# A change to a kernel

A Trainium2 kernel in Tile for eight cores. Each change is traced through the code before it is run; then its result is given, and at the end why.

## The inputs

From the reference program:

~~~python
kernel_name = 'mk_prb_d1_jaxref_r8_cf0fcd'
_drawn_inputs = setup_float32
def setup_float32(seed: int=0):
    np.random.seed(seed)
    _w = jnp.asarray
    def _L0_attn_setup():
        import jax, jax.numpy as jnp
        import numpy as np
        N_HEAD = 16
        NEG_INF = jnp.finfo(jnp.float32).min
        key = jax.random.key(0)
        k1, k2, k3, k4 = jax.random.split(key, 4)
        B, T, C = (4, 256, 128)
        x = jax.random.normal(k1, (B, T, C), dtype=jnp.float32)
        w_attn = jax.random.normal(k2, (C, 3 * C), dtype=jnp.float32) * C ** (-0.5)
        w_proj = jax.random.normal(k3, (C, C), dtype=jnp.float32) * C ** (-0.5)
        decay_raw = jax.random.normal(k4, (N_HEAD,), dtype=jnp.float32)
        return {'x': x, 'w_attn': w_attn, 'w_proj': w_proj, 'decay_raw': decay_raw}
    _L0_attn_in = _L0_attn_setup()
    def _L0_ffn_setup():
        import jax, jax.numpy as jnp
        import numpy as np
        B, T, D = (2, 256, 128)
        E, DFF, TOPK = (8, 512, 2)
        TEMPERATURE = 1.0
        key = jax.random.key(0)
        k_x, k_w1, k_w2, k_r = jax.random.split(key, 4)
        x = jax.random.normal(k_x, (B, T, D), dtype=jnp.float32)
        W1 = jax.random.normal(k_w1, (E, DFF, D), dtype=jnp.float32) * 0.02
        W2 = jax.random.normal(k_w2, (E, D, DFF), dtype=jnp.float32) * 0.02
        Wr = jax.random.normal(k_r, (E, D), dtype=jnp.float32) * 0.02
        return {'x': x, 'W1': W1, 'W2': W2, 'Wr': Wr}
    _L0_ffn_in = _L0_ffn_setup()
    _d = {'L0_attn_x': _L0_attn_in['x'], 'L0_attn_w_attn': _L0_attn_in['w_attn'], 'L0_attn_w_proj': _L0_attn_in['w_proj'], 'L0_attn_decay_raw': _L0_attn_in['decay_raw'], 'L0_ffn_W1': _L0_ffn_in['W1'], 'L0_ffn_W2': _L0_ffn_in['W2'], 'L0_ffn_Wr': _L0_ffn_in['Wr']}
    _x0 = _d['L0_attn_x']
    _d['L0_attn_x'] = jax.random.normal(jax.random.fold_in(jax.random.key(0), 1), (8, 512, 128), dtype=_x0.dtype)
    del _x0
    return _d
def setup_float32(seed=0):
    import zlib
    import numpy as np
    out = dict(_drawn_inputs(seed))
    spreads = {}
    factors = {}
    for name, (base, spread) in spreads.items():
        noise = np.random.default_rng([zlib.crc32(name.encode()), seed]).standard_normal(out[name].shape)
        drawn = base * np.exp(spread * noise) if base else spread * noise
        out[name] = jnp.asarray(drawn.astype(out[name].dtype))
    for name, factor in factors.items():
        out[name] = (out[name] * factor).astype(out[name].dtype)
    return out
def setup_inputs():
    return {k: jnp.asarray(v).astype(jnp.bfloat16) for k, v in setup_float32(0).items()}
~~~

## The kernel

This version passes the check below.

~~~python
from contextlib import ExitStack
import concourse.bass as bass
import concourse.tile as tile
from concourse import mybir
from concourse.libnrt import PhysicalAddress, get_dma_mask_from_physical, logical_to_physical_core_id
from concourse.masks import make_identity
F32 = mybir.dt.float32
BF16 = mybir.dt.bfloat16
ACT = mybir.ActivationFunctionType
ALU = mybir.AluOpType
AX = mybir.AxisListType
GROUP = [list(range(8))]
POOL, DVE, ACTE, PE = mybir.EngineType.Pool, mybir.EngineType.DVE, mybir.EngineType.Activation, mybir.EngineType.PE
CAP = 112
def input_shard_spec():
    all8 = ("core_a", "core_b", "hbm")
    return {
        "L0_attn_x": (all8, None, None),
        "L0_ffn_W1": (all8, None, None),
        "L0_ffn_W2": (all8, None, None),
        "L0_attn_decay_raw": (all8,),
    }
def kernel(tc, ins, outs):
    nc = tc.nc
    x_d, wa_d, wp_d = ins["L0_attn_x"], ins["L0_attn_w_attn"], ins["L0_attn_w_proj"]
    dec_d, w1_d, w2_d, wr_d = ins["L0_attn_decay_raw"], ins["L0_ffn_W1"], ins["L0_ffn_W2"], ins["L0_ffn_Wr"]
    out_d = outs[0]
    SCALE = float(8 ** -0.5)
    with tc.sbuf_pool(name="const", bufs=1) as cp, \
         tc.sbuf_pool(name="work", bufs=3) as wk, \
         tc.psum_pool(name="big", bufs=2) as pbig, \
         tc.psum_pool(name="acc", bufs=2) as pacc, \
         tc.psum_pool(name="yps", bufs=1) as pyp, \
         tc.tile_pool(name="dram", bufs=1, space=bass.MemoryType.DRAM) as dp, \
         tc.manual_schedule(engines={POOL, DVE, ACTE, PE}):
        nc.scalar.preload_act_table_set("natural_log_exp_and_others")
        x = cp.tile([128, 4, 128], BF16, name="x")
        nc.sync.dma_start(out=x[:], in_=x_d[0].rearrange("(p t) d -> p t d", t=4))
        dec = cp.tile([128, 2], BF16, name="dec")
        nc.scalar.dma_start(out=dec[:], in_=dec_d[:].unsqueeze(0).to_broadcast([128, 2]))
        wa = cp.tile([128, 384], BF16, name="wa")
        nc.sync.dma_start(out=wa[:], in_=wa_d[:, :])
        w1 = cp.tile([128, 4, 128], BF16, name="w1")
        nc.sync.dma_start(out=w1[:], in_=w1_d[0].rearrange("(t p) d -> p t d", p=128))
        w2 = cp.tile([128, 512], BF16, name="w2")
        nc.sync.dma_start(out=w2[:], in_=w2_d[0])
        wr = cp.tile([8, 128], BF16, name="wr")
        nc.sync.dma_start(out=wr[:], in_=wr_d[:, :])
        wp = cp.tile([128, 128], BF16, name="wp")
        nc.sync.dma_start(out=wp[:], in_=wp_d[:, :])
        zero = cp.tile([128, 512], BF16, name="zero")
        nc.gpsimd.memset(zero[:], 0.0)
        ypt = [pyp.tile([128, 512], F32, name=f"yp{i}") for i in range(2)]
        yp = [y[:, 0:288].rearrange("p (a h d) -> p a h d", a=2, h=16) for y in ypt]
        def warm(n):
            for _ in range(n):
                nc.tensor.matmul(ypt[1][:, 288:512], zero[:, 0:128], zero[:, 0:224], start=True, stop=True)
        warm(16)
        dist = cp.tile([128, 512], F32, name="dist")
        nc.gpsimd.iota(dist[:], pattern=[[1, 512]], base=0, channel_multiplier=-1,
                       allow_small_or_imprecise_dtypes=True)
        ident = cp.tile([128, 128], BF16, name="ident")
        make_identity(nc, ident[:])
        hmask = cp.tile([128, 16], F32, name="hmask")
        nc.gpsimd.memset(hmask[:], 1.0)
        nc.gpsimd.affine_select(out=hmask[:], in_=hmask[:], compare_op=ALU.is_ge, fill=0.0, base=0,
                                pattern=[[-8, 16]], channel_multiplier=1)
        nc.gpsimd.affine_select(out=hmask[:], in_=hmask[:], compare_op=ALU.is_ge, fill=0.0, base=7,
                                pattern=[[8, 16]], channel_multiplier=-1)
        ones = cp.tile([128, 128], BF16, name="ones")
        nc.gpsimd.memset(ones[:], 1.0)
        tri = cp.tile([128, 128], BF16, name="tri")
        nc.gpsimd.affine_select(out=tri[:], in_=ones[:], compare_op=ALU.is_ge, fill=0.0, base=0,
                                pattern=[[1, 128]], channel_multiplier=-1)
        va = cp.tile([128, 4, 16, 9], BF16, name="va")
        nc.gpsimd.memset(va[:], 1.0)
        iot = cp.tile([128, 8, CAP], BF16, name="iot")
        nc.gpsimd.iota(iot[:], pattern=[[0, 8], [1, CAP]], base=1, channel_multiplier=0, allow_small_or_imprecise_dtypes=True)
        iop = cp.tile([128, 1], F32, name="iop")
        nc.gpsimd.iota(iop[:], pattern=[[0, 1]], base=1, channel_multiplier=1, allow_small_or_imprecise_dtypes=True)
        nc.vector.tensor_scalar(dist[:], dist[:], 0.0, None, op0=ALU.max)
        lg = cp.tile([128, 512], F32, name="lg")
        nc.scalar.activation(lg[:], dist[:], ACT.Ln, bias=1.0)
        sp = cp.tile([128, 2], F32, name="sp")
        sp2 = cp.tile([128, 2], F32, name="sp2")
        sp3 = cp.tile([128, 2], F32, name="sp3")
        dcy = cp.tile([128, 2], F32, name="dcy")
        tmine = [cp.tile([128, 512], BF16, name=f"tmine{j}") for j in range(2)]
        toep = [cp.tile([128, 8, 512], BF16, name=f"toep{j}") for j in range(2)]
        wmine = cp.tile([128, 1024], BF16, name="wmine")
        wall = cp.tile([128, 8, 1024], BF16, name="wall")
        every = cp.tile([128, 8, 512], BF16, name="every")
        st = cp.tile([128, 4, 6], F32, name="st")
        mv = cp.tile([128, 4, 2], F32, name="mv")
        ve = cp.tile([128, 4], F32, name="ve")
        lnv = cp.tile([128, 4], F32, name="lnv")
        rstd = cp.tile([128, 4], F32, name="rstd")
        xn = cp.tile([128, 4, 128], BF16, name="xn")
        for i in range(2):
            for t in (2 * i, 2 * i + 1):
                nc.vector.bn_stats(st[:, t, :], x[:, t, :])
            for t in (2 * i, 2 * i + 1):
                nc.vector.bn_aggr(mv[:, t, :], st[:, t, :])
            hs = slice(2 * i, 2 * i + 2)
            nc.vector.tensor_scalar(ve[:, hs], mv[:, hs, 1], 1e-5, None, op0=ALU.add)
            nc.scalar.activation(lnv[:, hs], ve[:, hs], ACT.Ln)
            nc.scalar.activation(rstd[:, hs], lnv[:, hs], ACT.Exp, scale=-0.5)
        nc.vector.scalar_tensor_tensor(sp[:], dec[:], -1.0, dec[:], op0=ALU.mult, op1=ALU.min)
        nc.scalar.activation(sp2[:], sp[:], ACT.Exp)
        nc.scalar.activation(sp3[:], sp2[:], ACT.Ln, bias=1.0)
        for t in range(4):
            nc.vector.tensor_scalar(xn[:, t, :], x[:, t, :], mv[:, t, 0:1], rstd[:, t:t + 1],
                                    op0=ALU.subtract, op1=ALU.mult)
        nc.vector.scalar_tensor_tensor(dcy[:], dec[:], 0.0, sp3[:], op0=ALU.max, op1=ALU.add)
        def decay_table(j):
            u = wk.tile([128, 512], F32, name="u")
            nc.scalar.activation(u[:], lg[:], ACT.Ln, bias=1.0, scale=dcy[:, j:j + 1])
            nc.scalar.activation(tmine[j][:], u[:], ACT.Exp, scale=-1.0)
            nc.gpsimd.affine_select(out=tmine[j][:, 0:128], in_=tmine[j][:, 0:128],
                                    compare_op=ALU.is_ge, fill=0.0, base=0,
                                    pattern=[[1, 128]], channel_multiplier=-1)
        comm = ExitStack()
        cc = comm.enter_context(tc.collective(replica_groups=GROUP, shared_outs=[toep[0][:], toep[1][:], wall[:]], sems=3))
        inc = []
        def share(dst, src):
            inc.append(cc.remote_dma_broadcast_einops(dst[:], src[:], remote_sem=cc.sems[len(inc)], repeat="R p f -> S p R f"))
        decay_table(0)
        share(toep[0], tmine[0])
        decay_table(1)
        share(toep[1], tmine[1])
        pt = pacc.tile([128, 1024], BF16, name="acc")
        for f in range(4):
            nc.tensor.transpose(pt[:, f * 128:(f + 1) * 128], w1[:, f, :], ident[:])
        for f in range(4):
            nc.tensor.transpose(pt[:, 512 + f * 128:512 + (f + 1) * 128], w2[:, f * 128:(f + 1) * 128], ident[:])
        wrT = cp.tile([128, 8], BF16, name="wrT")
        pw = pbig.tile([128, 8], BF16, name="big")
        nc.tensor.transpose(pw[:], wr[:], ident[0:8, 0:8])
        nc.scalar.copy(wrT[:], pw[:])
        warm(6)
        pxt = pacc.tile([128, 512], BF16, name="acc")
        for t in range(4):
            nc.tensor.transpose(pxt[:, t * 128:(t + 1) * 128], xn[:, t, :], ident[:])
        xnT = cp.tile([128, 512], BF16, name="xnT")
        nc.vector.tensor_copy(xnT[:].rearrange("d (p t) -> d t p", t=4), pxt[:].rearrange("d (t p) -> d t p", t=4))
        xnT4 = xnT[:].rearrange("d (p t) -> d t p", t=4)
        warm(4)
        psk = pbig.tile([128, 512], F32, name="big")
        psq = pbig.tile([128, 512], F32, name="big")
        nc.tensor.matmul(psk[:], wa[:, 128:256], xnT[:], start=True, stop=True)
        nc.tensor.matmul(psq[:], wa[:, 0:128], xnT[:], start=True, stop=True)
        kT = cp.tile([128, 512], BF16, name="kT")
        nc.vector.tensor_copy(kT[:], psk[:])
        qT = cp.tile([128, 512], BF16, name="qT")
        nc.scalar.copy(qT[:], psq[:])
        lgt = cp.tile([128, 4, 8], F32, name="lgt")
        plg = pacc.tile([128, 4, 8], F32, name="acc")
        for t in range(4):
            nc.tensor.matmul(plg[:, t, :], xnT4[:, t, :], wrT[:], start=True, stop=True)
        nc.scalar.copy(lgt[:], plg[:])
        nc.scalar.copy(wmine[:], pt[:])
        share(wall, wmine)
        nc.gpsimd.memset(every[:], 0.0)
        warm(4)
        heads = [2 * i + j for j in range(2) for i in range(8)]
        km = {}
        def mask_k(n, m=1):
            for h in heads[n:n + m]:
                km[h] = cp.tile([128, 512], BF16, name=f"km{h}")
                nc.vector.tensor_scalar(km[h][:], kT[:], hmask[:, h:h + 1], None, op0=ALU.mult)
        mask_k(0, 2)
        SH = {}
        e_of, p_of = {}, {}
        def score(q, n):
            hs = heads[4 * q:4 * q + 4]
            s = pbig.tile([128, 2, 512], F32, name="big")
            if n < 4:
                for jj in range(2):
                    h = hs[2 * (n // 2) + jj]
                    if n % 2 == 0:
                        nc.tensor.matmul(s[:, jj, :], km[h][:, 0:128], qT[:], start=True, stop=True)
                    else:
                        nc.tensor.matmul(s[:, jj, 0:384], km[h][:, 128:256], qT[:, 128:512], start=True, stop=True)
                        nc.tensor.matmul(s[:, jj, 384:512], km[h][:, 384:512], qT[:, 384:512], start=True, stop=True)
            else:
                for jj in range(4):
                    nc.tensor.matmul(s[:, jj // 2, (jj % 2) * 256:(jj % 2) * 256 + 256], km[hs[jj]][:, 256:384],
                                     qT[:, 256:512], start=True, stop=True)
            e = wk.tile([128, 2, 512], BF16, name="e", bufs=12)
            nc.scalar.activation(e[:], s[:], ACT.Exp, scale=SCALE)
            e_of[q, n] = e
        def weigh(q, n, eng=None):
            eng = eng or (nc.gpsimd if (q, n) in on_pool else nc.vector)
            tp = toep[q // 2]
            e = e_of[q, n]
            p = wk.tile([128, 2, 512], BF16, name="p", bufs=12)
            p_of[q, n] = p
            i0 = 4 * (q % 2) + 2 * (n // 2)
            if n == 4:
                i0 = 4 * (q % 2)
                eng.tensor_tensor(p[:].rearrange("p a (b c) -> p (a b) c", b=2), e[:].rearrange("p a (b c) -> p (a b) c", b=2),
                                        tp[:, i0:i0 + 4, 0:256], op=ALU.mult)
            elif n % 2 == 0:
                eng.tensor_tensor(p[:], e[:], tp[:, i0:i0 + 2, :], op=ALU.mult)
            else:
                eng.tensor_tensor(p[:, :, 0:384], e[:, :, 0:384], tp[:, i0:i0 + 2, 0:384], op=ALU.mult)
                eng.tensor_tensor(p[:, :, 384:512], e[:, :, 384:512], tp[:, i0:i0 + 2, 0:128], op=ALU.mult)
        def attend(q, i):
            h = heads[4 * q + i]
            pa, pb, pc = p_of[q, 2 * (i // 2)], p_of[q, 2 * (i // 2) + 1], p_of[q, 4]
            jj = i % 2
            for qt in range(4):
                for ki in range(qt + 1):
                    d = (qt - ki) * 128
                    if ki == 0:
                        lt = pa[:, jj, d:d + 128]
                    elif ki == 1:
                        lt = pb[:, jj, d:d + 128]
                    elif ki == 2:
                        lt = pc[:, i // 2, (i % 2) * 256 + d:(i % 2) * 256 + d + 128]
                    else:
                        lt = pb[:, jj, 384:512]
                    nc.tensor.matmul(yp[qt // 2][:, qt % 2, h, :], lt, va[:, ki, h, :], start=(ki == 0), stop=(ki == qt))
        def v_proj():
            pv = pacc.tile([128, 4, 128], F32, name="acc")
            for t in range(4):
                nc.tensor.matmul(pv[:, t, :], xnT[:, t * 128:(t + 1) * 128], wa[:, 256:384], start=True, stop=True)
            nc.vector.tensor_copy(va[:, :, :, 0:8], pv[:].rearrange("p t (h d) -> p t h d", h=16))
        mk = cp.tile([128, 4, 8], BF16, name="mk")
        gate = cp.tile([128, 4, 8], BF16, name="gate")
        posm = cp.tile([128, 4, 8], BF16, name="posm")
        G = [cp.tile([128, 8, CAP], BF16, name=f"G{t}") for t in range(4)]
        GT = cp.tile([128, 4, 8, 128], BF16, name="GT")
        posb = cp.tile([128, 4, 8, 128], BF16, name="posb")
        xg = [cp.tile([128, 8, CAP], BF16, name=f"xg{q}") for q in range(2)]
        gsl = cp.tile([128, 2, 8], F32, name="gsl")
        pos_d = dp.tile([32, 128], BF16, name="pos_d")
        def route_top2():
            m8 = cp.tile([128, 4, 8], F32, name="m8")
            for t in range(4):
                nc.vector.max(m8[:, t, :], lgt[:, t, :])
            el = cp.tile([128, 4, 8], F32, name="el")
            nc.vector.tensor_tensor(mk[:], lgt[:], m8[:, :, 1:2].to_broadcast([128, 4, 8]), op=ALU.is_ge)
            nc.vector.tensor_tensor(el[:], lgt[:], m8[:, :, 0:1].to_broadcast([128, 4, 8]), op=ALU.subtract)
            SH["el"] = el
        def route_pos():
            pp = pacc.tile([128, 2, 2, 8], F32, name="acc")
            nc.tensor.matmul(pp[:].rearrange("p q t e -> p (q t e)"), tri[:], mk[:].rearrange("p t e -> p (t e)"), start=True, stop=False)
            nc.tensor.matmul(pp[:, :, 1, :], ones[:], mk[:].rearrange("p (q t) e -> p q t e", q=2)[:, :, 0, :], start=False, stop=True)
            nc.vector.tensor_tensor(posm[:], pp[:].rearrange("p q t e -> p (q t) e"), mk[:], op=ALU.mult)
            ptp = pacc.tile([32, 128], BF16, name="acc")
            nc.tensor.transpose(ptp[:], posm[:].rearrange("p t e -> p (t e)"), ident[:])
            pst = cp.tile([32, 128], BF16, name="pst")
            nc.vector.tensor_copy(pst[:], ptp[:])
            nc.sync.dma_start(out=pos_d[:], in_=pst[:])
            nc.sync.dma_start(out=posb[0:CAP].rearrange("p t e k -> p (t e k)"),
                              in_=pos_d[:].rearrange("a b -> (a b)").unsqueeze(0).to_broadcast([CAP, 4096]))
        def route_gate():
            el = SH["el"]
            ee = cp.tile([128, 4, 8], F32, name="ee")
            nc.scalar.activation(ee[:], el[:], ACT.Exp)
            nc.vector.tensor_tensor(ee[:], ee[:], mk[:], op=ALU.mult)
            gs = cp.tile([128, 4], F32, name="gs")
            nc.vector.reduce_sum(gs[:], ee[:], axis=AX.X)
            gr = cp.tile([128, 4], F32, name="gr")
            nc.vector.reciprocal(gr[:], gs[:])
            nc.vector.tensor_tensor(gate[:], ee[:], gr[:].unsqueeze(2).to_broadcast([128, 4, 8]), op=ALU.mult)
        pose = [cp.tile([128, 8, CAP], BF16, name=f"pose{t}") for t in range(4)]
        def spread(t):
            nc.gpsimd.tensor_copy(pose[t][:], posm[:, t, :].unsqueeze(2).to_broadcast([128, 8, CAP]))
        def make_g(t):
            nc.vector.tensor_tensor(G[t][:], iot[:], pose[t][:], op=ALU.is_equal)
        def make_gt(t):
            nc.vector.tensor_scalar(GT[0:CAP, t], posb[0:CAP, t], iop[0:CAP, 0:1], None, op0=ALU.is_equal)
        def gather(q, half):
            pg = pacc.tile([128, 4, CAP], F32, name="acc")
            for k in range(2):
                t = 2 * q + k
                nc.tensor.matmul(pg[:], xn[:, t, :], G[t][:, 4 * half:4 * half + 4, :], start=(k == 0), stop=(k == 1))
            nc.vector.tensor_copy(xg[q][:, 4 * half:4 * half + 4, :], pg[:])
        def slot_gates():
            pgs = pacc.tile([CAP, 2, 8], F32, name="acc")
            for q in range(2):
                for e in range(8):
                    for k in range(2):
                        t = 2 * q + k
                        nc.tensor.matmul(pgs[:, q, e:e + 1], G[t][:, e, :], gate[:, t, e:e + 1], start=(k == 0), stop=(k == 1))
            nc.vector.tensor_copy(gsl[0:CAP], pgs[:])
        steps = [(q, n) for q in range(4) for n in range(5)]
        on_pool = {(1, 0), (1, 2), (2, 0), (2, 2), (3, 0)}
        M = lambda n: (lambda: mask_k(n))
        W = lambda q, n: (lambda: weigh(q, n))
        plan = {
            0: [M(2), M(3), v_proj, route_top2, M(4), route_pos, M(5), M(6)],
            1: [M(7), route_gate, W(0, 0), lambda: [spread(t) for t in range(4)]],
            2: [W(0, 1)],
            3: [W(0, 2), lambda: make_g(0)],
            4: [W(0, 3), lambda: make_g(1), M(8)],
            5: [W(0, 4), M(9), lambda: make_g(2)],
            6: [W(1, 0), lambda: cc.wait_inc(cc.sems[1], inc[1], acquire=[toep[1][:]]), M(10), lambda: make_g(3)],
            7: [W(1, 1), M(11)],
            8: [W(1, 2), M(12)],
            9: [W(1, 3), M(13)],
            10: [W(1, 4), M(14), lambda: gather(0, 0)],
            11: [W(2, 0), M(15), lambda: gather(0, 1)],
            12: [W(2, 1)],
            13: [W(2, 2), lambda: cc.wait_inc(cc.sems[2], inc[2], acquire=[wall[:]])],
            14: [W(2, 3), lambda: gather(1, 0)],
            15: [W(2, 4), lambda: gather(1, 1)],
            16: [W(3, 0)],
            17: [W(3, 1), slot_gates],
            18: [W(3, 2)],
            19: [W(3, 3), W(3, 4)],
        }
        cc.wait_inc(cc.sems[0], inc[0], acquire=[toep[0][:]])
        for i, (q, n) in enumerate(steps):
            score(q, n)
            for f in plan.get(i, []):
                f()
            if i >= 7 and (i - 7) % 5 < 4:
                attend((i - 7) // 5, (i - 7) % 5)
        comm.close()
        units = [(q, i) for q in range(2) for i in range(4)]
        h_of, y_of = {}, {}
        def up(u):
            q, i = units[u]
            ph = pbig.tile([128, 2, 512], F32, name="big")
            for k in range(2):
                e = 2 * i + k
                for f in range(4):
                    nc.tensor.matmul(ph[:, k, f * CAP:(f + 1) * CAP], wall[:, e, f * 128:(f + 1) * 128], xg[q][:, e, :], start=True, stop=True)
            ht = wk.tile([128, 2, 4 * CAP], BF16, name="ht")
            nc.scalar.activation(ht[:], ph[:, :, 0:4 * CAP], ACT.Silu)
            h_of[u] = ht
        def down(u):
            q, i = units[u]
            py = pacc.tile([128, 2, 128], F32, name="acc")
            for k in range(2):
                e = 2 * i + k
                for f in range(4):
                    nc.tensor.matmul(py[0:CAP, k, :], h_of[u][:, k, f * CAP:(f + 1) * CAP],
                                     wall[:, e, 512 + f * 128:512 + (f + 1) * 128], start=(f == 0), stop=(f == 3))
            ys = wk.tile([128, 2, 128], BF16, name="ys")
            nc.vector.tensor_tensor(ys[0:CAP], py[0:CAP], gsl[0:CAP, q, 2 * i:2 * i + 2].unsqueeze(2).to_broadcast([CAP, 2, 128]), op=ALU.mult)
            y_of[u] = ys
        up(0)
        attend(2, 3)
        for i in range(4):
            attend(3, i)
        up(1)
        for t in range(2):
            make_gt(t)
        yn = cp.tile([128, 4, 16, 8], BF16, name="yn")
        rl = cp.tile([128, 4, 16], F32, name="rl")
        for i in range(2):
            nc.vector.reciprocal(rl[:, 2 * i:2 * i + 2, :], yp[i][:, :, :, 8])
            for k in range(2):
                t = 2 * i + k
                nc.vector.tensor_tensor(yn[:, t], yp[i][:, k, :, 0:8], rl[:, t, :].unsqueeze(2).to_broadcast([128, 16, 8]), op=ALU.mult)
        down(0)
        pyt = pacc.tile([128, 512], BF16, name="acc")
        for t in range(4):
            nc.tensor.transpose(pyt[:, t * 128:(t + 1) * 128], yn[:, t].rearrange("p h d -> p (h d)"), ident[:])
        ynT = cp.tile([128, 512], BF16, name="ynT")
        nc.vector.tensor_copy(ynT[:], pyt[:])
        pf = pyp.tile([128, 4, 128], F32, name="yp0")
        nc.tensor.matmul(pf[:].rearrange("p t d -> p (t d)"), ident[:], x[:].rearrange("p t d -> p (t d)"), start=True, stop=False, skip_group_check=True)
        up(2)
        down(1)
        for t in range(4):
            nc.tensor.matmul(pf[:, t, :], ynT[:].rearrange("c (p t) -> c t p", t=4)[:, t, :], wp[:], start=False, stop=False, skip_group_check=True)
        def combine(u):
            q, i = units[u]
            for k in range(2):
                e = 2 * i + k
                for t in (2 * q, 2 * q + 1):
                    nc.tensor.matmul(pf[:, t, :], GT[0:CAP, t, e, :], y_of[u][0:CAP, k, :], start=False, stop=(e == 7), skip_group_check=True)
        combine(0)
        for t in range(2, 4):
            make_gt(t)
        for u in range(2, 8):
            if u + 1 < 8:
                up(u + 1)
            down(u)
            combine(u - 1)
        combine(7)
        omine = cp.tile([128, 4, 128], BF16, name="omine")
        nc.vector.tensor_copy(omine[:], pf[:])
        with tc.collective(replica_groups=GROUP, shared_outs=[every[:]], sems=1) as cc:
            for arm in tc.SwitchCoreId([mybir.EngineType.Pool]):
                rank = arm.logical % 8
                base = arm.logical - rank
                phys = [logical_to_physical_core_id(base % 128 + r, arm.node_id_4 & 1, trn_type="TRN2") for r in range(8)]
                masks = [get_dma_mask_from_physical(phys[r], phys[0]) for r in range(8)]
                if rank:
                    to = PhysicalAddress.from_phys(phys[0])
                    cc.remote_dma(every[:, rank, :], omine[:].rearrange("p t d -> p (t d)"), remote_sem=cc.sems[0],
                                  pid=to.pnc, routing_id=to.rid, dma_engine_mask=masks[rank])
                else:
                    cc.wait_entry_barrier(synchronizes=[every[:]])
                    cc.wait_inc(cc.sems[0], sum(bin(m).count("1") for m in masks[1:]), acquire=[every[:, 1:, :]])
        nc.scalar.dma_start(out=out_d[0].rearrange("(p t) d -> p (t d)", t=4), in_=omine[:].rearrange("p t d -> p (t d)"))
        nc.sync.dma_start(out=out_d[1:8].rearrange("b (p t) d -> p b (t d)", t=4), in_=every[:, 1:, :])
~~~

## The check

Each version is built for the chip and then run in the instruction-level simulator with its race detector on. The run must end, and the outputs must be finite and agree with the reference within bounds. A version can fail by a data race, a semaphore race, a deadlock, NaN or inf, wrong values, a read of memory that it has not written, or a refusal by the build. The simulator fills memory that was never written with NaN and refuses most reads of bytes that still belong to an earlier tile. Tile gives a tile its slot at its first write; tiles of one tag take their slots in the order in which the code first writes them, while other ready work may be reordered; a deadlock over slots is found when the kernel is built. The race detector takes semaphore waits and drains, with what follows from them, as order. Queue order serves between TensorE's matmuls and transposes, except in the row-tile case below; on another engine it does not order a compute instruction's write after an earlier compute instruction's read, whatever the distance. It also counts as data races, when nothing orders them, two engines on one PSUM bank and 32-partition quadrant, reads included; two matmuls from different row tiles of one tiling mode into one bank and quadrant; and two Pool instructions in which different Q7 cores both read or both write the same 16 partitions, the cores being counted from each operand's start partition. A wait on an engine's compute instruction covers its earlier compute instructions. Most reads of SBUF or PSUM bytes last written under another tensor's name are refused, padding included.

## Change 1, to the kernel above

~~~diff
--- before.py
+++ after.py
@@ -36,8 +36,9 @@
         nc.scalar.preload_act_table_set("natural_log_exp_and_others")
         x = cp.tile([128, 4, 128], BF16, name="x")
         nc.sync.dma_start(out=x[:], in_=x_d[0].rearrange("(p t) d -> p t d", t=4))
-        dec = cp.tile([128, 2], BF16, name="dec")
-        nc.scalar.dma_start(out=dec[:], in_=dec_d[:].unsqueeze(0).to_broadcast([128, 2]))
+        dec = cp.tile([128, 1], BF16, name="dec")
+        for j in range(2):
+            nc.scalar.dma_start(out=dec[64 * j:64 * j + 64, :], in_=dec_d[j:j + 1].unsqueeze(0).to_broadcast([64, 1]))
         wa = cp.tile([128, 384], BF16, name="wa")
         nc.sync.dma_start(out=wa[:], in_=wa_d[:, :])
         w1 = cp.tile([128, 4, 128], BF16, name="w1")
@@ -48,7 +49,7 @@
         nc.sync.dma_start(out=wr[:], in_=wr_d[:, :])
         wp = cp.tile([128, 128], BF16, name="wp")
         nc.sync.dma_start(out=wp[:], in_=wp_d[:, :])
-        zero = cp.tile([128, 512], BF16, name="zero")
+        zero = cp.tile([128, 256], BF16, name="zero")
         nc.gpsimd.memset(zero[:], 0.0)
         ypt = [pyp.tile([128, 512], F32, name=f"yp{i}") for i in range(2)]
         yp = [y[:, 0:288].rearrange("p (a h d) -> p a h d", a=2, h=16) for y in ypt]
@@ -59,6 +60,9 @@
         dist = cp.tile([128, 512], F32, name="dist")
         nc.gpsimd.iota(dist[:], pattern=[[1, 512]], base=0, channel_multiplier=-1,
                        allow_small_or_imprecise_dtypes=True)
+        half = cp.tile([128, 1], F32, name="half")
+        nc.vector.memset(half[0:64, :], 0.0)
+        nc.vector.memset(half[64:128, :], 64.0)
         ident = cp.tile([128, 128], BF16, name="ident")
         make_identity(nc, ident[:])
         hmask = cp.tile([128, 16], F32, name="hmask")
@@ -72,21 +76,31 @@
         tri = cp.tile([128, 128], BF16, name="tri")
         nc.gpsimd.affine_select(out=tri[:], in_=ones[:], compare_op=ALU.is_ge, fill=0.0, base=0,
                                 pattern=[[1, 128]], channel_multiplier=-1)
-        va = cp.tile([128, 4, 16, 9], BF16, name="va")
-        nc.gpsimd.memset(va[:], 1.0)
+        caus = cp.tile([128, 64], BF16, name="caus")
+        for j in range(2):
+            nc.vector.tensor_copy(caus[64 * j:64 * j + 64, :], tri[64 * j:64 * j + 64, 64 * j:64 * j + 64])
+        va = cp.tile([128, 8, 8, 18], BF16, name="va")
+        nc.gpsimd.memset(va[:], 0.0)
+        nc.gpsimd.memset(va[0:64, :, :, 8:9], 1.0)
+        nc.gpsimd.memset(va[64:128, :, :, 17:18], 1.0)
         iot = cp.tile([128, 8, CAP], BF16, name="iot")
         nc.gpsimd.iota(iot[:], pattern=[[0, 8], [1, CAP]], base=1, channel_multiplier=0, allow_small_or_imprecise_dtypes=True)
         iop = cp.tile([128, 1], F32, name="iop")
         nc.gpsimd.iota(iop[:], pattern=[[0, 1]], base=1, channel_multiplier=1, allow_small_or_imprecise_dtypes=True)
-        nc.vector.tensor_scalar(dist[:], dist[:], 0.0, None, op0=ALU.max)
+        NP = 3
+        pbuf = [[cp.tile([128, 2, 512 - 64 * kb + 64 * (kb % 2)], BF16, name=f"p{kb}_{b}") for kb in range(8)] for b in range(NP)]
+        for b in range(NP):
+            for kb in (1, 3, 5, 7):
+                nc.gpsimd.memset(pbuf[b][kb][:, :, 0:64], 0.0)
+        nc.vector.tensor_scalar(dist[:], dist[:], half[:, 0:1], 0.0, op0=ALU.add, op1=ALU.max)
         lg = cp.tile([128, 512], F32, name="lg")
         nc.scalar.activation(lg[:], dist[:], ACT.Ln, bias=1.0)
-        sp = cp.tile([128, 2], F32, name="sp")
-        sp2 = cp.tile([128, 2], F32, name="sp2")
-        sp3 = cp.tile([128, 2], F32, name="sp3")
-        dcy = cp.tile([128, 2], F32, name="dcy")
-        tmine = [cp.tile([128, 512], BF16, name=f"tmine{j}") for j in range(2)]
-        toep = [cp.tile([128, 8, 512], BF16, name=f"toep{j}") for j in range(2)]
+        sp = cp.tile([128, 1], F32, name="sp")
+        sp2 = cp.tile([128, 1], F32, name="sp2")
+        sp3 = cp.tile([128, 1], F32, name="sp3")
+        dcy = cp.tile([128, 1], F32, name="dcy")
+        tmine = cp.tile([128, 512], BF16, name="tmine")
+        toep = cp.tile([128, 8, 512], BF16, name="toep")
         wmine = cp.tile([128, 1024], BF16, name="wmine")
         wall = cp.tile([128, 8, 1024], BF16, name="wall")
         every = cp.tile([128, 8, 512], BF16, name="every")
@@ -112,31 +126,26 @@
             nc.vector.tensor_scalar(xn[:, t, :], x[:, t, :], mv[:, t, 0:1], rstd[:, t:t + 1],
                                     op0=ALU.subtract, op1=ALU.mult)
         nc.vector.scalar_tensor_tensor(dcy[:], dec[:], 0.0, sp3[:], op0=ALU.max, op1=ALU.add)
-        def decay_table(j):
-            u = wk.tile([128, 512], F32, name="u")
-            nc.scalar.activation(u[:], lg[:], ACT.Ln, bias=1.0, scale=dcy[:, j:j + 1])
-            nc.scalar.activation(tmine[j][:], u[:], ACT.Exp, scale=-1.0)
-            nc.gpsimd.affine_select(out=tmine[j][:, 0:128], in_=tmine[j][:, 0:128],
-                                    compare_op=ALU.is_ge, fill=0.0, base=0,
-                                    pattern=[[1, 128]], channel_multiplier=-1)
         comm = ExitStack()
-        cc = comm.enter_context(tc.collective(replica_groups=GROUP, shared_outs=[toep[0][:], toep[1][:], wall[:]], sems=3))
+        cc = comm.enter_context(tc.collective(replica_groups=GROUP, shared_outs=[toep[:], wall[:]], sems=2))
         inc = []
         def share(dst, src):
             inc.append(cc.remote_dma_broadcast_einops(dst[:], src[:], remote_sem=cc.sems[len(inc)], repeat="R p f -> S p R f"))
-        decay_table(0)
-        share(toep[0], tmine[0])
-        decay_table(1)
-        share(toep[1], tmine[1])
-        pt = pacc.tile([128, 1024], BF16, name="acc")
+        u = cp.tile([128, 512], F32, name="u")
+        nc.scalar.activation(u[:], lg[:], ACT.Ln, bias=1.0, scale=dcy[:, 0:1])
+        nc.scalar.activation(tmine[:], u[:], ACT.Exp, scale=-1.0)
+        nc.gpsimd.tensor_tensor(tmine[:, 0:64], tmine[:, 0:64], caus[:], op=ALU.mult)
+        share(toep, tmine)
+        nc.gpsimd.memset(every[:], 0.0)
+        pt = pbig.tile([128, 1024], BF16, name="big")
         for f in range(4):
             nc.tensor.transpose(pt[:, f * 128:(f + 1) * 128], w1[:, f, :], ident[:])
         for f in range(4):
             nc.tensor.transpose(pt[:, 512 + f * 128:512 + (f + 1) * 128], w2[:, f * 128:(f + 1) * 128], ident[:])
         wrT = cp.tile([128, 8], BF16, name="wrT")
-        pw = pbig.tile([128, 8], BF16, name="big")
+        pw = pacc.tile([128, 8], BF16, name="acc")
         nc.tensor.transpose(pw[:], wr[:], ident[0:8, 0:8])
-        nc.scalar.copy(wrT[:], pw[:])
+        nc.vector.tensor_copy(wrT[:], pw[:])
         warm(6)
         pxt = pacc.tile([128, 512], BF16, name="acc")
         for t in range(4):
@@ -145,7 +154,7 @@
         nc.vector.tensor_copy(xnT[:].rearrange("d (p t) -> d t p", t=4), pxt[:].rearrange("d (t p) -> d t p", t=4))
         xnT4 = xnT[:].rearrange("d (p t) -> d t p", t=4)
         warm(4)
-        psk = pbig.tile([128, 512], F32, name="big")
+        psk = pacc.tile([128, 512], F32, name="acc")
         psq = pbig.tile([128, 512], F32, name="big")
         nc.tensor.matmul(psk[:], wa[:, 128:256], xnT[:], start=True, stop=True)
         nc.tensor.matmul(psq[:], wa[:, 0:128], xnT[:], start=True, stop=True)
@@ -158,74 +167,59 @@
         for t in range(4):
             nc.tensor.matmul(plg[:, t, :], xnT4[:, t, :], wrT[:], start=True, stop=True)
         nc.scalar.copy(lgt[:], plg[:])
-        nc.scalar.copy(wmine[:], pt[:])
-        share(wall, wmine)
-        nc.gpsimd.memset(every[:], 0.0)
         warm(4)
-        heads = [2 * i + j for j in range(2) for i in range(8)]
-        km = {}
-        def mask_k(n, m=1):
-            for h in heads[n:n + m]:
-                km[h] = cp.tile([128, 512], BF16, name=f"km{h}")
-                nc.vector.tensor_scalar(km[h][:], kT[:], hmask[:, h:h + 1], None, op0=ALU.mult)
+        kmp = [cp.tile([128, 8, 2, 64], BF16, name=f"km{g}") for g in range(8)]
+        def mask_k(h, m=1):
+            for i in range(h, h + m):
+                nc.vector.tensor_scalar(kmp[i // 2][:, :, i % 2, :], kT[:].rearrange("c (b k) -> c b k", b=8), hmask[:, i:i + 1], None, op0=ALU.mult)
         mask_k(0, 2)
         SH = {}
-        e_of, p_of = {}, {}
-        def score(q, n):
-            hs = heads[4 * q:4 * q + 4]
+        blocks = [[0], [1, 7], [2, 6], [3, 5], [4]]
+        e_of = {}
+        def score(g, n):
             s = pbig.tile([128, 2, 512], F32, name="big")
-            if n < 4:
-                for jj in range(2):
-                    h = hs[2 * (n // 2) + jj]
-                    if n % 2 == 0:
-                        nc.tensor.matmul(s[:, jj, :], km[h][:, 0:128], qT[:], start=True, stop=True)
-                    else:
-                        nc.tensor.matmul(s[:, jj, 0:384], km[h][:, 128:256], qT[:, 128:512], start=True, stop=True)
-                        nc.tensor.matmul(s[:, jj, 384:512], km[h][:, 384:512], qT[:, 384:512], start=True, stop=True)
-            else:
-                for jj in range(4):
-                    nc.tensor.matmul(s[:, jj // 2, (jj % 2) * 256:(jj % 2) * 256 + 256], km[hs[jj]][:, 256:384],
-                                     qT[:, 256:512], start=True, stop=True)
+            if n == 4:
+                s = s[:, 0, :].rearrange("p (a c) -> p a c", a=2)
             e = wk.tile([128, 2, 512], BF16, name="e", bufs=12)
-            nc.scalar.activation(e[:], s[:], ACT.Exp, scale=SCALE)
-            e_of[q, n] = e
-        def weigh(q, n, eng=None):
-            eng = eng or (nc.gpsimd if (q, n) in on_pool else nc.vector)
-            tp = toep[q // 2]
-            e = e_of[q, n]
-            p = wk.tile([128, 2, 512], BF16, name="p", bufs=12)
-            p_of[q, n] = p
-            i0 = 4 * (q % 2) + 2 * (n // 2)
             if n == 4:
-                i0 = 4 * (q % 2)
-                eng.tensor_tensor(p[:].rearrange("p a (b c) -> p (a b) c", b=2), e[:].rearrange("p a (b c) -> p (a b) c", b=2),
-                                        tp[:, i0:i0 + 4, 0:256], op=ALU.mult)
-            elif n % 2 == 0:
-                eng.tensor_tensor(p[:], e[:], tp[:, i0:i0 + 2, :], op=ALU.mult)
-            else:
-                eng.tensor_tensor(p[:, :, 0:384], e[:, :, 0:384], tp[:, i0:i0 + 2, 0:384], op=ALU.mult)
-                eng.tensor_tensor(p[:, :, 384:512], e[:, :, 384:512], tp[:, i0:i0 + 2, 0:128], op=ALU.mult)
-        def attend(q, i):
-            h = heads[4 * q + i]
-            pa, pb, pc = p_of[q, 2 * (i // 2)], p_of[q, 2 * (i // 2) + 1], p_of[q, 4]
-            jj = i % 2
-            for qt in range(4):
-                for ki in range(qt + 1):
-                    d = (qt - ki) * 128
-                    if ki == 0:
-                        lt = pa[:, jj, d:d + 128]
-                    elif ki == 1:
-                        lt = pb[:, jj, d:d + 128]
-                    elif ki == 2:
-                        lt = pc[:, i // 2, (i % 2) * 256 + d:(i % 2) * 256 + d + 128]
-                    else:
-                        lt = pb[:, jj, 384:512]
-                    nc.tensor.matmul(yp[qt // 2][:, qt % 2, h, :], lt, va[:, ki, h, :], start=(ki == 0), stop=(ki == qt))
+                e = e[:, 0, :].rearrange("p (a c) -> p a c", a=2)
+            e_of[g, n] = e
+            for a in range(2):
+                c = 0
+                for kb in blocks[n]:
+                    w = 512 - 64 * kb
+                    nc.tensor.matmul(s[:, a, c:c + w], kmp[2 * g + a][:, kb].rearrange("c a k -> c (a k)"), qT[:, 64 * kb:512], start=True, stop=True)
+                    c += w
+            nc.scalar.activation(e, s, ACT.Exp, scale=SCALE)
+        def weigh(g, n):
+            eng = nc.gpsimd if (g, n) in on_pool else nc.vector
+            c = 0
+            for kb in blocks[n]:
+                w, z = 512 - 64 * kb, 64 * (kb % 2)
+                eng.tensor_tensor(pbuf[g % NP][kb][:, :, z:z + w], e_of[g, n][:, :, c:c + w], toep[:, 2 * g:2 * g + 2, 0:w], op=ALU.mult)
+                c += w
+        def attend(g, a, qts):
+            pr = 2 * g + a
+            for qt in qts:
+                for kb in range(2 * qt + 2):
+                    d = 128 * qt - 64 * kb + 64 * (kb % 2)
+                    nc.tensor.matmul(yp[qt // 2][:, qt % 2, 2 * pr:2 * pr + 2, :].rearrange("p h d -> p (h d)"), pbuf[g % NP][kb][:, a, d:d + 128],
+                                     va[:, kb, pr, :], start=(kb == 0), stop=(kb == 2 * qt + 1))
+        def attend_part(g, i):
+            attend(g, i // 2, (0, 1, 2) if i % 2 == 0 else (3,))
+        xd = cp.tile([128, 8, 2, 64], BF16, name="xd")
         def v_proj():
-            pv = pacc.tile([128, 4, 128], F32, name="acc")
-            for t in range(4):
-                nc.tensor.matmul(pv[:, t, :], xnT[:, t * 128:(t + 1) * 128], wa[:, 256:384], start=True, stop=True)
-            nc.vector.tensor_copy(va[:, :, :, 0:8], pv[:].rearrange("p t (h d) -> p t h d", h=16))
+            for j in range(2):
+                nc.vector.tensor_copy(xd[:, :, j, :], xnT[:].rearrange("d (b k) -> d b k", b=8))
+            for i in range(2):
+                pv = pacc.tile([128, 4, 8, 2, 8], F32, name="acc")
+                for k in range(4):
+                    kb = 4 * i + k
+                    nc.tensor.matmul(pv[:, k].rearrange("p a b c -> p (a b c)"),
+                                     xd[:, kb].rearrange("d a k -> d (a k)"),
+                                     wa[:, 256:384], start=True, stop=True)
+                for j in range(2):
+                    nc.vector.tensor_copy(va[64 * j:64 * j + 64, 4 * i:4 * i + 4, :, 9 * j:9 * j + 8], pv[64 * j:64 * j + 64, :, :, j, :])
         mk = cp.tile([128, 4, 8], BF16, name="mk")
         gate = cp.tile([128, 4, 8], BF16, name="gate")
         posm = cp.tile([128, 4, 8], BF16, name="posm")
@@ -288,23 +282,27 @@
             nc.vector.tensor_copy(gsl[0:CAP], pgs[:])
         steps = [(q, n) for q in range(4) for n in range(5)]
         on_pool = {(1, 0), (1, 2), (2, 0), (2, 2), (3, 0)}
-        M = lambda n: (lambda: mask_k(n))
+        M = lambda h: (lambda: mask_k(h))
         W = lambda q, n: (lambda: weigh(q, n))
+        score(0, 0)
+        mask_k(2, 2)
+        nc.vector.tensor_copy(wmine[:], pt[:])
+        share(wall, wmine)
+        cc.wait_inc(cc.sems[0], inc[0], acquire=[toep[:]])
         plan = {
-            0: [M(2), M(3), v_proj, route_top2, M(4), route_pos, M(5), M(6)],
-            1: [M(7), route_gate, W(0, 0), lambda: [spread(t) for t in range(4)]],
-            2: [W(0, 1)],
-            3: [W(0, 2), lambda: make_g(0)],
-            4: [W(0, 3), lambda: make_g(1), M(8)],
-            5: [W(0, 4), M(9), lambda: make_g(2)],
-            6: [W(1, 0), lambda: cc.wait_inc(cc.sems[1], inc[1], acquire=[toep[1][:]]), M(10), lambda: make_g(3)],
-            7: [W(1, 1), M(11)],
-            8: [W(1, 2), M(12)],
-            9: [W(1, 3), M(13)],
-            10: [W(1, 4), M(14), lambda: gather(0, 0)],
-            11: [W(2, 0), M(15), lambda: gather(0, 1)],
-            12: [W(2, 1)],
-            13: [W(2, 2), lambda: cc.wait_inc(cc.sems[2], inc[2], acquire=[wall[:]])],
+            1: [v_proj, route_top2],
+            2: [route_pos, W(0, 0), lambda: [spread(t) for t in range(4)], M(4), M(5)],
+            3: [W(0, 1), M(6), M(7)],
+            4: [W(0, 2), W(0, 3), lambda: make_g(0)],
+            5: [W(0, 4), lambda: make_g(1), M(8)],
+            6: [W(1, 0), M(9), lambda: make_g(2), route_gate],
+            7: [W(1, 1), M(10), lambda: make_g(3)],
+            8: [W(1, 2), M(11)],
+            9: [W(1, 3), M(12)],
+            10: [W(1, 4), M(13), lambda: gather(0, 0)],
+            11: [W(2, 0), M(14), lambda: gather(0, 1)],
+            12: [W(2, 1), M(15)],
+            13: [W(2, 2), lambda: cc.wait_inc(cc.sems[1], inc[1], acquire=[wall[:]])],
             14: [W(2, 3), lambda: gather(1, 0)],
             15: [W(2, 4), lambda: gather(1, 1)],
             16: [W(3, 0)],
@@ -312,13 +310,16 @@
             18: [W(3, 2)],
             19: [W(3, 3), W(3, 4)],
         }
-        cc.wait_inc(cc.sems[0], inc[0], acquire=[toep[0][:]])
+        LAG, parts = 8, []
         for i, (q, n) in enumerate(steps):
-            score(q, n)
+            if i:
+                score(q, n)
             for f in plan.get(i, []):
                 f()
-            if i >= 7 and (i - 7) % 5 < 4:
-                attend((i - 7) // 5, (i - 7) % 5)
+            if n < 4:
+                parts.append((q, n))
+            if i >= LAG and i % 5 != 4:
+                attend_part(*parts.pop(0))
         comm.close()
         units = [(q, i) for q in range(2) for i in range(4)]
         h_of, y_of = {}, {}
@@ -344,9 +345,8 @@
             nc.vector.tensor_tensor(ys[0:CAP], py[0:CAP], gsl[0:CAP, q, 2 * i:2 * i + 2].unsqueeze(2).to_broadcast([CAP, 2, 128]), op=ALU.mult)
             y_of[u] = ys
         up(0)
-        attend(2, 3)
-        for i in range(4):
-            attend(3, i)
+        for a in parts:
+            attend_part(*a)
         up(1)
         for t in range(2):
             make_gt(t)
~~~

### Trace

**Step 1. The diff in order.**
- `dec` becomes [128,1], filled by two 64-partition DMAs. `zero` shrinks to 256 columns.
- New `half` [128,1] and `caus` [128,64]. `va` becomes [128,8,8,18] with three memsets.
- New `pbuf`: 3 sets of 8 tiles, with the 64-column pads of odd blocks zeroed. `dist` gains a pointer scalar.
- `sp*`, `dcy`, `tmine` and `toep` become single tiles. The collective has `sems=2`.
- `pt` moves to tag "big"; `pw` and `psk` move to "acc". The `wrT` copy moves to DVE.
- `km` becomes `kmp`, eight pair tiles. `score`, `weigh`, `attend` and `v_proj` work on 64-key blocks.
- `score(0, 0)`, `mask_k(2, 2)`, the `wmine` copy, its share and the first wait now stand before `plan`. The plan is reordered, and `LAG` and `parts` drive `attend_part`.

**Step 2. Constants.** `warm` reads `zero[:, 0:128]` and `zero[:, 0:224]`, both inside 256. `dist` is max(c - p + half, 0): at p=70, c=10 that is 10-70+64=4, the distance from local key 6. `caus[70, c]` copies `tri[70, 64+c]`, which is 1 for c>=6, so the diagonal block is causal. `dcy` holds head 2r on partitions 0-63 and 2r+1 on 64-127, so `toep[:, r]` serves pair r. Each new DVE instruction here has one tensor input, and input and output start in the same half. These lines hold.

**Step 3. `va` on Pool.** Does `nc.gpsimd.memset(va[64:128, :, :, 17:18], 1.0)` race with `nc.gpsimd.memset(va[:], 0.0)`? Counted from the operand's start, core 0 writes partitions 64-79 in the second, while core 4 wrote them in the first. The Trainium skill's GPSIMD Engine Reference says consecutive Pool instructions are no barrier between cores and that a semaphore wait is needed where one reads partitions that a different core wrote in the one before. The overlap is write after write on one tile, a dependency that Tile tracks and for which it generates semaphores. Whether it emits this wait on the same engine is not printed. This remains a possible fault, not a certain one.

**Step 4. PSUM slots.** "big" has two slots of two banks, "acc" two of one bank, and `yp0` and `yp1` one bank each: eight banks. `pv` is 4·8·2·8 = 512 fp32, one bank. "big" is first written by `pt`, `psq`, then `s(0,0)`. The third needs `psq` released by `nc.scalar.copy(qT[:], psq[:])`, or `pt` released by the later `wmine` copy on DVE. Neither release depends on `score(0, 0)`, since `wmine` reads only `pt`. No cycle over slots follows. In "acc", `pw` is freed by the DVE `wrT` copy before `psk`, and `pxt` by the `xnT` copy before `plg`.

**Step 5. `kmp`, writers against readers.** The writers are in `mask_k`: `nc.vector.tensor_scalar(kmp[i // 2][:, :, i % 2, :], ...)`. The first call is `mask_k(0, 2)`, with i = 0 and 1. Both have i // 2 = 0, so it fills both halves of `kmp[0]` and touches no other tile.

The next call in program order that concerns these tiles is `score(0, 0)`. Its loop `for a in range(2)` reads `kmp[2 * g + a][:, kb]` with g=0, kb=0. For a=0 that is `kmp[0]`, written. For a=1 it is `kmp[1]`, columns of both halves of block 0.

Who has written `kmp[1]`? Heads 2 and 3 are needed. `mask_k(2, 2)` writes them, and it stands on the line after `score(0, 0)`:
`score(0, 0)` / `mask_k(2, 2)`.
The tiles are created by `kmp = [cp.tile([128, 8, 2, 64], BF16, name=f"km{g}") ...]` with no memset. Nothing else stores to them.

Could dependency tracking pull the mask ahead? A dependency goes from an earlier traced access to a later one. Here the traced order is read then write, so the mask becomes a write after the read, and it is kept behind the matmul rather than in front. Engine order under `tc.manual_schedule` does not invert it either. The a=1 matmul therefore loads a stationary operand that was never written, on every schedule.

**Step 6. Was the older order the same?** The old `score(0, 0)` read `km[0]` and `km[2]` through `heads = [2 * i + j ...]`, the first two entries, which `mask_k(0, 2)` filled. In the new numbering one step of n=0 covers four heads, 0 to 3, so the two-head prologue is too short by heads 2 and 3.

**Step 7. Later groups.** `score(1, 0)` at i=5 needs heads 4-7: M(4), M(5) at step 2 and M(6), M(7) at step 3. `score(2, 0)` at i=10 needs 8-11, and M(11) is at step 8. `score(3, 0)` at i=15 needs 12-15, and M(15) is at step 12. Only group 0's first score is early.

**Step 8. Scores and weights.** Block widths are n=0: 512; n=1: 448+64; n=2: 384+128; n=3: 320+192; n=4: 256 for each a in one bank. All read columns of `e` are written. `pbuf` width is w+z: for kb=7, 64+64=128. `attend` with qt=3, kb=7 uses d = 384-448+64 = 0, so columns 0:128, pad then data. With qt=0, kb=1, d = 0, likewise. With qt=3, kb=0, d=384, ending at 512. The first `kb` carries `start` and groups run one after another, so no open group loses its bits.

**Step 9. `parts` and `pbuf` reuse.** Pops come at i=8 (0,0), 10, 11, 12 (0,3), 13 (1,0), 15, 16, 17, 18 (2,0); seven parts remain after the loop. W(0,4) is at 5, W(1,4) at 10 and W(2,4) at 15, each before its readers. W(3,0) rewrites `pbuf[0]` at 16, after the last group-0 part at 12. This order is sound.

**Step 10. `v_proj` and the semaphores.** `xd` duplicates each 64-token block, so PSUM partition 64j+k holds token k. The copies take heads of parity j into columns 9j to 9j+8, matching the ones at 8 and 17. `share(toep, tmine)` takes sem 0 and `share(wall, wmine)` sem 1; the waits use `inc[0]` and `inc[1]`. Sem 1 is waited on at step 13, before `up(0)` reads `wall`. Nothing stale is left.

**Step 11. Operand forms and space.** `nc.scalar.activation(e, s, ...)` passes tiles without `[:]` when n<4; whether the builder takes that is not printed. SBUF falls on balance: +30 KiB for `pbuf` against -24 KiB for `p` and -8 KiB for `toep`, with `u` losing 4 KiB.

**Step 12. Weighing.** The certain fault is the a=1 matmul of `score(0, 0)` reading `kmp[1]` before any store to it. It comes early and holds on every schedule. Forecast: a read of never-written memory is reported there; a build that trips over a tile read before its first write would be the less likely form of the same fault.

Verdict before the run: it reads memory that it has not written, or goes out of bounds (chance of passing: 4 in 100).

### Result

The version read memory that it had not written, or went out of bounds.

~~~text
concourse.bass_interp.WorkerFailure: Worker process crashed during simulation: 1 (exit code 1), 2 (exit code 1), 3 (exit code 1), 4 (exit code 1), 5 (exit code 1), 6 (exit code 1), 7 (exit code 1), 8 (exit code 1)
Worker 1 raised RuntimeError: Attempt to read data for sbuf tensor km1_313 (id: 71) accessed memory that's uninitialized
(The other workers' errors are in this exception's `raised`, and on stderr.)
~~~

## Trying a fix

Step 5 of the trace found this fault: `km1_313` in the message is `kmp[1]`, the tile of heads 2 and 3. A repair has to supply both masks before `score(0, 0)`; swapping the two adjacent lines does so, and step 7 clears the later groups.

~~~diff
--- before.py
+++ after.py
@@ -285,6 +285,6 @@
         M = lambda h: (lambda: mask_k(h))
         W = lambda q, n: (lambda: weigh(q, n))
+        mask_k(2, 2)
         score(0, 0)
-        mask_k(2, 2)
         nc.vector.tensor_copy(wmine[:], pt[:])
         share(wall, wmine)
~~~

Both halves of `kmp[1]` are now stored before the matmul that loads them, and the dependency runs from write to read. The masks need only `kT` and `hmask`, so no cycle over slots and no extra space arises. The main risk is a second fault: the Pool memset of `va` that starts at partition 64 writes its partitions with other Q7 cores than the memset of `va[:]`. A pass is somewhat likelier than that. Chance of passing: 62 in 100.

The patched version passed the check.

The run confirms the cause: with the two lines swapped, every check passes, though nothing was run on a chip. The patch cures the fault, since both heads' keys are stored before they are read. It gives up no part of the change, and the matmul for `a` = 0 still needs only `kmp[0]`. Widening the prologue to `mask_k(0, 4)` and dropping the later call would serve as well.

## Why change 1 failed

The rule, from the check's text, is that a version can fail by a read of memory that it has not written; without a manual dependency, Tile orders a store before a read only if the code places it first. Before the change, `mask_k(0, 2)` filled `km[0]` and `km[2]`, exactly the two heads of the first score.

A chip would be harmed too (not run): by the code, block 0's scores for heads 2 and 3 would come from whatever bytes lay in that tile.

The trace in hindsight. Three side remarks were wrong, without harm to the verdict. Step 1 says that `sp*` and `dcy` become single tiles, but each was one tile already and only narrows from two columns to one. Step 2 gives each new DVE instruction one tensor input, but the two memsets of `half` have none. Step 4 says that neither release depends on `score(0, 0)`. Yet the `wmine` copy, which frees `pt`, follows `mask_k(2, 2)` on DVE, and by step 5 that mask waits for the read in `score(0, 0)`. With DVE kept in code order, only the release of `psq` by the `qT` copy is independent, and it is enough to keep out a cycle. Step 5 decided the verdict and holds. Recounting confirms step 7's mask steps, step 9's nine pops with seven parts left, and step 11's 30 KiB for `pbuf`.

Two doubts were left open on unprinted builder behaviour. The overlapping `va` memsets in step 3 and `activation(e, s, ...)` in step 11 both stand unchanged in the patched version, so the builder accepts the operands and the detector found no race at the memsets there. No chip run is shown for the memsets.

To carry over. When a change packs more heads into the tiles that one step reads, recount which tiles the prologue fills before the first step, and check that every store precedes the first read in program order.
